# A change to a kernel

A Trainium2 kernel in raw Bass. Each change is traced through the code before it is run; then its result is given, and at the end why.

## The inputs

From the reference program:

~~~python
kernel_name = 'mk_macaron_d1_jaxref_r8_d968ab'
_drawn_inputs = setup_inputs
def setup_inputs(seed: int=0):
    np.random.seed(seed)
    _w = jnp.asarray
    def _L0_attn_setup():
        import jax, jax.numpy as jnp
        import numpy as np
        D_MODEL = 128
        N_HEADS = 4
        N_KV_HEADS = 2
        HEAD_DIM = D_MODEL // N_HEADS
        N_REP = N_HEADS // N_KV_HEADS
        EPS_RMS = 1e-06
        EPS_NORM = 1e-12
        def _rmsnorm(x, w):
            var = jnp.mean(jnp.square(x), axis=-1, keepdims=True)
            return x * jax.lax.rsqrt(var + EPS_RMS) * w
        def _l2norm(x):
            n = jnp.sqrt(jnp.sum(jnp.square(x), axis=-1, keepdims=True))
            return x / jnp.maximum(n, EPS_NORM)
        key = jax.random.key(seed)
        ks = jax.random.split(key, 8)
        B, L = (2, 512)
        s = 0.02
        return {'x': jax.random.normal(ks[0], (B, L, D_MODEL), dtype=jnp.float32), 'norm_w': jnp.ones((D_MODEL,), dtype=jnp.float32), 'Wq': jax.random.normal(ks[1], (D_MODEL, N_HEADS * HEAD_DIM), dtype=jnp.float32) * s, 'Wk': jax.random.normal(ks[2], (D_MODEL, N_KV_HEADS * HEAD_DIM), dtype=jnp.float32) * s, 'Wv': jax.random.normal(ks[3], (D_MODEL, N_KV_HEADS * HEAD_DIM), dtype=jnp.float32) * s, 'Wo': jax.random.normal(ks[4], (N_HEADS * HEAD_DIM, D_MODEL), dtype=jnp.float32) * s, 'gate': jnp.asarray(0.1, dtype=jnp.float32), 'log_temperature': jnp.asarray(np.log(10.0), dtype=jnp.float32)}
    _L0_attn_in = _L0_attn_setup()
    def _L0_ffn_setup():
        import jax, jax.numpy as jnp
        import numpy as np
        DIM = 128
        HIDDEN = 384
        SCALE = 1.0 / 127.0
        def _dequant(w_int, dtype):
            return w_int.astype(dtype) * jnp.asarray(SCALE, dtype)
        key = jax.random.key(seed)
        k_x, k_g, k_u, k_d = jax.random.split(key, 4)
        x = jax.random.normal(k_x, (4, 256, DIM), dtype=jnp.float32)
        w_gate = jax.random.randint(k_g, (HIDDEN, DIM), -127, 128, dtype=jnp.int32)
        w_up = jax.random.randint(k_u, (HIDDEN, DIM), -127, 128, dtype=jnp.int32)
        w_down = jax.random.randint(k_d, (DIM, HIDDEN), -127, 128, dtype=jnp.int32)
        return {'x': x, 'w_gate': w_gate, 'w_up': w_up, 'w_down': w_down}
    _L0_ffn_in = _L0_ffn_setup()
    _d = {'L0_attn_x': _L0_attn_in['x'], 'L0_attn_norm_w': _L0_attn_in['norm_w'], 'L0_attn_Wq': _L0_attn_in['Wq'], 'L0_attn_Wk': _L0_attn_in['Wk'], 'L0_attn_Wv': _L0_attn_in['Wv'], 'L0_attn_Wo': _L0_attn_in['Wo'], 'L0_attn_gate': _L0_attn_in['gate'], 'L0_attn_log_temperature': _L0_attn_in['log_temperature'], 'L0_ffn_w_gate': _L0_ffn_in['w_gate'], 'L0_ffn_w_up': _L0_ffn_in['w_up'], 'L0_ffn_w_down': _L0_ffn_in['w_down']}
    _x0 = _d['L0_attn_x']
    _d['L0_attn_x'] = jax.random.normal(jax.random.fold_in(jax.random.key(seed), 1), (8, 1024, 128), dtype=_x0.dtype)
    del _x0
    return _d
def setup_inputs(seed=0):
    import zlib
    import numpy as np
    out = dict(_drawn_inputs(seed))
    spreads = {'L0_attn_norm_w': (1.0, 0.6)}
    factors = {'L0_attn_Wq': 64.0, 'L0_attn_Wk': 64.0, 'L0_attn_Wv': 64.0, 'L0_attn_Wo': 64.0}
    for name, (base, spread) in spreads.items():
        noise = np.random.default_rng([zlib.crc32(name.encode()), seed]).standard_normal(out[name].shape)
        drawn = base * np.exp(spread * noise) if base else spread * noise
        out[name] = jnp.asarray(drawn.astype(out[name].dtype))
    for name, factor in factors.items():
        out[name] = (out[name] * factor).astype(out[name].dtype)
    return out
~~~

## The kernel

This version passes the check below. Parts that the changes do not touch are left out, as marked.

~~~python
import concourse.bass as bass
from concourse import mybir
from contextlib import ExitStack
dt = mybir.dt
ALU = mybir.AluOpType
ACT = mybir.ActivationFunctionType
AXX = mybir.AxisListType.X
def macaron_kernel(nc, x, norm_w, wq, wk, wv, wo, gate, log_temp, w_gate, w_up, w_down, out):
    f32, f16, bf16, i32 = dt.float32, dt.float16, dt.bfloat16, dt.int32
    P = 128
    B, L, D = x.shape
    HID = w_gate.shape[0]
    NJ = HID // P
# ... lines 14 to 17 left out
    TPC = 4
    CH = TPC * P
    NT = B * L // P
    NC = NT // TPC
# ... lines 22 to 28 left out
    ot = out.rearrange("b l d -> (b l) d").rearrange("(t p) d -> p t d", p=P)
    ctx = ExitStack()
    with ctx:
        def sb(name, shape, d=f32):
            return ctx.enter_context(nc.sbuf_tensor(name, shape, d))
        def sem(name):
            return ctx.enter_context(nc.semaphore(name))
        X = sb("X", [P, NT, D])
# ... lines 37 to 63 left out
        k_ffn = sb("k_ffn", [P, 1])
        k_lim = sb("k_lim", [P, 1])
        k_exp = sb("k_exp", [P, 1])
        k_wo = sb("k_wo", [P, 1])
        gate_t = sb("gate_t", [P, 1])
        lt_t = sb("lt_t", [P, 1])
# ... lines 70 to 76 stand in the diff
        XS = [w_words[:, i * CH:(i + 1) * CH].bitcast(f16).rearrange("p (s t n) -> p s t n", s=2, t=TPC)
              for i in range(2)]
        NW = 1
        WD = sb("WD", [P, NW, P])
        SG = sb("SG", [P, NJ, CH])
        H = [sb(f"H{i}", [P, NJ, CH]) for i in range(2)]
        CUT = CH
        HH = [sb(f"HH{i}", [P, NJ * CH - CUT], f16) for i in range(2)]
        HL = [sb(f"HL{i}", [P, NJ * CH - CUT], f16) for i in range(2)]
# ... lines 86 to 107 left out
        PVS = sb("PVS", [P, 2, CH])
        RD = sb("RD", [P, CH])
# ... lines 110 to 112 left out
        ON = sb("ON", [P, CH])
        OH = sb("OH", [P, CH], f16)
        OL = sb("OL", [P, CH], f16)
        ps = ctx.enter_context(nc.psum_tensor("ps", [P, 8, CH], f32))
        bank = [ps[:, 2 * i:2 * i + 2, :] for i in range(4)]
        G, U = ps[:, 0:NJ, :], ps[:, NJ:2 * NJ, :]
        XP = bank[3][:, 0, :]
        DN = bank[3][:, 1, :].rearrange("p (t d) -> p t d", t=TPC)
        SCORES = bank[0:2]
        PVD = bank[2][:, :, :]
# ... lines 123 to 125 left out
        loads = [(0, 1), (1, 2)] + [(c, c + 2) for c in range(2, NC, 2)]
        s_xin = [sem(f"s_xin{i}") for i in range(len(loads))]
        s_w = [sem(f"s_w{i}") for i in range(3)]
        s_lt, s_gate_in = sem("s_lt"), sem("s_gate_in")
        s_low, s_wtl = sem("s_low"), sem("s_wtl")
        (s_cast, s_wo_in, s_one, s_wready, s_wprep, s_wt, s_wpe, s_kact, s_const, s_hot) = [sem("s_" + n) for n in (
            "cast", "wo_in", "one", "wready", "wprep", "wt", "wpe", "kact", "const", "hot")]
        (s_stat, s_rstd, s_xn, s_xh, s_xl, s_gate, s_up, s_silu, s_h, s_hh, s_hl, s_dn,
         s_res, s_out, s_wd) = [sem("s_" + n) for n in (
            "stat", "rstd", "xn", "xh", "xl", "gate", "up", "silu", "h", "hh", "hl", "dn",
            "res", "out", "wd")]
        (a_stat, a_rstd, a_coef, a_xn, a_y, a_xh, a_xl, a_sq, a_ss, a_inv, a_qn, a_hi, a_h2, a_lo, a_full,
# ... lines 138 to 143 stand in the diff
        def w_part(r):
            lo, hi = w_parts[r]
            return w_bank[r].bitcast(f16).rearrange("p (j n) -> p j n", n=P)[:, 0:hi - lo, :]
        block = ctx.enter_context(nc.Block())
        def drive(eng, step, n, head, tail):
            for i in range(head):
                step(i, i)
            with eng.Fori(0, (n - head - tail) // 2) as it:
                for u in range(2):
                    step(head + u, it * 2 + (head + u))
            for i in range(n - tail, n):
# ... lines 155 to 161 stand in the diff
                    if 0 <= k + off < NC and (op, k + off) not in early:
                        op(k + off, c + off)
            def single(i):
                step(i, i)
                if i in after:
                    after[i]()
            if not loop:
                for i in range(-hi, NC - lo):
                    single(i)
                return
            for i in range(-hi, first):
                single(i)
            with eng.Fori(0, (last - first) // 2) as it:
                for u in range(2):
                    step(first + u, it * 2 + (first + u))
            for i in range(last, NC - lo):
                single(i)
        def tiles(c):
            return X[:, bass.ds(c * TPC, TPC), :] if not isinstance(c, int) else \
                X[:, c * TPC:(c + 1) * TPC, :]
        def tile(c, t):
            if isinstance(c, int):
                return X[:, c * TPC + t, :]
            return X[:, bass.ds(c * TPC + t, 1), :].rearrange("p t d -> p (t d)")
        def o_norm(e, m, first=False):
            e.wait_ge(a_pvc, 2 * m + 2)
            if not first:
                e.wait_ge(a_ol, m)
# ... lines 190 to 195 stand in the diff
            e.wait_ge(a_pvc, 2 * m + 2)
            e.wait_ge(a_ol, m)
# ... lines 198 to 205 stand in the diff
        def o_lo(e, m):
            e.wait_ge(a_oh, m + 1)
            e.tensor_tensor(OL[:, :], ON[:, :], OH[:, :], ALU.subtract).then_inc(a_ol, 1)
        def group(g):
            ph, c = divmod(g, NC)
            return [0, 1, 2, 2, 3, 4][c] if g < 6 else 2 + c // 2 if not ph else NC // 2 + 2 + c // 2
        def loaded(e, c):
            for i, (lo, hi) in enumerate(loads):
                if lo <= c < hi:
                    e.wait_ge(s_xin[i], 16)
        def hidden_16(k):
            return H[k % 2].rearrange("p j n -> p (j n)")[:, CUT:]
        def ffn_dve(e, ph, only=None, after={}, between={}):
            def stats(k, c):
                if ph == 0:
                    loaded(e, c)
                g = c + NC * ph
# ... lines 223 to 227 left out
            def aggregate(k, c):
                e.wait_ge(s_stat, 2 * (c + NC * ph) + 1)
                if ph:
                    e.wait_ge(s_rstd, 3 * group(NC))
# ... lines 232 to 234 left out
            def moments(k, c):
                stats(k, c)
                aggregate(k, c)
            def hidden(k, c):
                g = c + NC * ph
                e.wait_ge(s_silu, g + 1)
                e.wait_ge(s_up, g + 1)
                if k >= 2 or ph:
                    e.wait_ge(s_dn, g - 1)
# ... lines 244 to 257 stand in the diff
                        .then_inc(a_last, 1)
            def x_lo(k, c):
                e.wait_ge(s_xl, c)
                e.wait_ge(s_xh, c + 1)
                e.tensor_tensor(XS[k % 2][:, 1, :, :], XN[k % 2][:, :, :], XS[k % 2][:, 0, :, :],
                                ALU.subtract).then_inc(s_xl, 1)
            if only is not None:
                ops = dict(stats=stats, aggregate=aggregate, moments=moments, hidden=hidden, x_lo=x_lo)
                for name, c in only:
                    ops[name](c, c)
                return
# ... lines 269 to 275 stand in the diff
                g = c + NC * ph
                r = 3 * group(g)
# ... lines 278 to 280 left out
                if ph:
                    e.wait_ge(s_xn, NC)
                e.tensor_tensor(nb, mean, minus[:, 0:n, :], ALU.mult)
                e.tensor_tensor(rs, var, eps_ln[:, 0:n, :], ALU.add).then_inc(s_rstd, 1)
# ... lines 285 to 287 left out
                e.tensor_tensor(nb, nb, rs, ALU.mult).then_inc(s_rstd, 1)
            def rstd_first(k, c):
                rstd(k, c, 1)
            def rstd_pair(k, c):
                if not ph and c in (4, 5):
                    rstd(k, c, 1)
                elif c % 2 == 0:
                    rstd(k, c)
            def x_hi(k, c):
                g = c + NC * ph
# ... lines 298 to 300 left out
            def x_lo(k, c):
                e.wait_ge(s_xh, c + NC * ph + 1)
                if not ph and k == 2:
                    e.wait_ge(s_xl, 2)
# ... lines 305 to 319 stand in the diff
                    ops[name](c, c)
# ... lines 321 to 328 stand in the diff
                e.wait_ge(s_rstd, 3 * group(g) + 3)
                if k >= 2 or ph:
# ... lines 331 to 335 left out
            def x_hi(k, c):
                g = c + NC * ph
# ... lines 338 to 343 left out
            def silu(k, c):
                g = c + NC * ph
                e.wait_ge(s_gate, g + 1)
                if k >= 1 or ph:
# ... lines 348 to 358 stand in the diff
            if only is not None:
                ops = dict(normalise=normalise, x_hi=x_hi, silu=silu)
                for name, c in only:
                    ops[name](c, c)
# ... lines 363 to 373 stand in the diff
                    for a, (wp, xp) in enumerate(passes):
                        i = e.matmul(out[:, j, :], WT[:, wp, w * NJ + j, :], XT[k % 2][:, xp, :],
                                     start=a == 0, stop=a == len(passes) - 1)
                return i
            def gate_(k, c):
                g = c + NC * ph
# ... lines 380 to 382 left out
                if ph == 0 and k == 0:
                    e.wait_ge(s_wt, 1)
                    if low:
                        e.wait_ge(s_wtl, 3)
                if ph and k == 0:
                    e.wait_ge(a_exp, 2 * NG * B)
                products(k, 0, G).then_inc(s_gate, 1)
            def up(k, c):
                g = c + NC * ph
                if k >= 1 or ph:
                    e.wait_ge(s_h, g)
                if ph == 0 and k == 0:
                    e.wait_ge(s_wt, 2)
# ... lines 396 to 413 stand in the diff
                        e.wait_ge(s_hl, g + 1)
                    elif not wp:
# ... lines 416 to 438 stand in the diff
            return i_
        groups = [(qc, i) for qc in range(QCS) for i in range(TPC * (qc + 1))]
        NG = len(groups)
        G0 = TPC
        USES = {0: [("qkv", 0, 0), ("qkv", 0, 1)], 1: [("qkv", 1, 0), ("qkv", 1, 1)],
                3: [("wo", 1)], 8: [("rows", 0)], 10: [("wo", 0)], 11: [("rows", 1)]}
        MOVED = {0: [], 1: [], 3: USES[0], 4: USES[1]}
# ... lines 446 to 450 left out
        def bank_uses(shift):
            def planned(us):
                return [v for u in us
# ... lines 454 to 459 stand in the diff
                  [(k, u) for k in range(B) for g in range(NG) for u in uses_in(k, g)]
            reads = {a_cp: 0, a_free: 0}
            USE = {}
            for n, (k, u) in enumerate(seq):
                s = a_cp if u[0] == "qkv" else a_free
                reads[s] += 1
                USE[k, u] = (n, s, reads[s])
            in_batch = [u for g in range(NG) for u in uses_in(1, g)]
            PER = {a_cp: sum(u[0] == "qkv" for u in in_batch),
                   a_free: sum(u[0] != "qkv" for u in in_batch), a_full: len(in_batch)}
            def home(n):
                return XP if n < 4 else MB[n % 2]
            def at_batch(s, k, b, v):
                return v if k is None or isinstance(b, int) else v + (b - k) * PER[s]
            def await_full(e, k, b, u):
                n = USE[k, u][0]
                e.wait_ge(a_full, at_batch(a_full, k, b, n + 1))
                return home(n)
            def await_read(e, k, b, u):
                n, s, v = USE[k, u]
                e.wait_ge(s, at_batch(s, k, b, v))
            return uses_in, await_full, await_read, seq, USE, home
# ... lines 482 to 488 stand in the diff
                n = width(g)
                G = b * NG + g
                if k * NG + g >= 1:
                    e.wait_ge(a_exp, 2 * G + hp - 1)
                if hp == 0 and i == 0:
                    e.wait_ge((d_u if shift else d_t)[qc], b * 16 + 16)
                diag = i >= TPC * qc
                for h in range(2):
                    o = SCORES[hp][:, h, 0:n]
                    i_ = e.matmul(o, QKT[k % 2][:, i // TPC, NH + hp, i % TPC * P:(i % TPC + 1) * P],
                                  QKT[k % 2][:, qc, 2 * hp + h, CH - n:CH], start=True, stop=True)
                if diag:
                    for h in range(2):
                        i_ = e.matmul(SCORES[hp][:, h, 0:P], ident16[:, :], causal[:, :], start=False,
                                      stop=True, skip_group_check=True)
                i_.then_inc(a_s, 1)
            def weigh(k, b, g):
                qc, i = groups[g]
                n = width(g)
                G = b * NG + g
                e.wait_ge(a_exp, 2 * G + 2)
                again = i == 0 and k * QCS + qc >= 1
                if again:
                    e.wait_ge(a_pvc, 2 * (b * QCS + qc) - 1)
# ... lines 513 to 517 left out
                if again:
                    e.wait_ge(a_pvc, 2 * (b * QCS + qc))
# ... lines 520 to 523 left out
                i_.then_inc(a_pv, 1)
            def use(k, b, u):
                rb = 0 if k is None else b + 1 if u[0] != "wo" else b - u[1]
                n = USE[k, u][0]
                dst = home(n)
# ... lines 529 to 532 left out
                if n >= 4:
                    pk, pu = seq[n - 2]
                    if k is None or isinstance(b, int):
                        await_read(e, pk, pk, pu)
                    else:
                        await_read(e, pk, b + (pk - k), pu)
# ... lines 539 to 558 left out
                else:
                    e.wait_ge(a_ol, rb * 2 + u[1] + 1)
                    i_ = project(e, dst)
                i_.then_inc(a_full, 1)
            if first is not None:
                use(None, None, ("qkv",) + first)
                return
            early = [u for k, u in seq if k is None and u[0] != "qkv" and u[:2] != ("m", 1)]
            late = [u for k, u in seq if k is None and u[0] != "qkv" and u not in early]
            e.wait_ge(a_cp, 4)
            e.wait_ge(s_h, NC)
            if shift:
                e.wait_ge(s_res, NC)
                for u in early:
                    use(None, None, u)
            def keep_running(n):
                for _ in range(n):
                    e.matmul(XP, ident16[:, :], WT[:, 0, 0:4, :].rearrange("p j n -> p (j n)"), start=True,
                             stop=True)
            if not shift:
# ... lines 579 to 581 left out
            if not shift:
                keep_running(5)
            def step(k, b):
                for g in range(NG):
                    if g + 1 < NG:
                        scores(k, b, g + 1, 0)
                        scores(k, b, g + 1, 1)
# ... lines 589 to 594 stand in the diff
                            use(None, None, u)
                    if k == 0 and g == 3:
                        e.wait_ge(s_res, NC)
# ... lines 598 to 603 stand in the diff
            _, await_full, await_read, _, _, _ = bank_uses(shift)
            def exps(k, b, g):
                n = width(g)
                G = b * NG + g
                for hp in range(2):
                    e.wait_ge(a_s, 2 * G + hp + 1)
                    if hp == 0 and k * NG + g >= 2:
                        e.wait_ge(a_pv, G - 1)
                    e.activation(PT[g % 2][:, 2 * hp:2 * hp + 2, 0:n], SCORES[hp][:, :, 0:n], ACT.Exp,
                                 scale=k_exp[:, 0:1]).then_inc(a_exp, 1)
            def x_hi(m, half):
# ... lines 615 to 627 left out
            def squares(kk, m, k, b, half):
                await_read(e, k, b, ("qkv", half, 1))
# ... lines 630 to 634 left out
            def stack_hi(m, half):
                e.wait_ge(a_qn, m + 1)
                if not (isinstance(m, int) and m < 2):
                    e.wait_ge((d_u if shift else d_t)[half], (m - half) * 8)
                e.activation(ST[half][:, :, :, 0, :].rearrange("p h t d -> p t h d"),
                             QN[half][:, :, :, :], ACT.Copy).then_inc(a_hi, 1)
            def pv_out(m, G, first=False):
                e.wait_ge(a_pv, G)
                if not first:
                    e.wait_ge(a_on, m)
                for i in range(2):
                    e.activation(PVS[:, i, :], PVD[:, i, :], ACT.Copy).then_inc(a_pvc, 1)
            if first is not None:
                what, half, *c = first
                if what == "v_out":
                    v_out(0, half, None, None, half, *c)
                elif what == "squares":
                    squares(0, half, None, None, half)
                else:
                    stack_hi(half, half)
# ... lines 655 to 661 stand in the diff
                    if g == 0 and k >= 1:
                        pv_out(b * 2 - 1, b * NG)
                    if g == G0 and k >= 1:
                        pv_out(b * 2, b * NG + G0)
                    if g + 1 < NG:
                        exps(k, b, g + 1)
                    elif k + 1 < B:
                        exps(k + 1, b + 1, 0)
                    if g == 2 and k >= 1:
                        o_hi(e, b * 2 - 1)
                    if g == 8:
                        o_hi(e, b * 2)
                    if k == B - 1 and g in HEAD:
                        ffn_act(e, 1, [("normalise", HEAD[g])])
                    if k == 0 and g == G0 - 1:
                        pv_out(0, G0, True)
                    if k + 1 < B:
                        if k == 0 and g == 1:
                            x_hi(3, 1)
# ... lines 681 to 684 left out
                        if g_ in (5, 6):
                            stack_hi(m0 + (g_ == 6), int(g_ == 6))
                    if k + 2 < B and g in (9, 10):
# ... lines 688 to 694 stand in the diff
                rstds_b(m, q)
            def rstds_a(m, q):
                e.wait_ge(a_stat, 2 * m + 2)
                if not (isinstance(m, int) and m < 4):
                    e.wait_ge(a_y, m - 3)
                e.tensor_tensor(rv[q], AMV[q][:, :, 1], eps_ln[:, 0, :], ALU.add).then_inc(a_coef, 1)
                e.wait_ge(a_coef, 5 * m - 9)
                e.tensor_tensor(RMS[q], rv[q], eps_rms[:, :], ALU.mult).then_inc(a_coef, 1)
                e.wait_ge(a_coef, 5 * m - 8)
                e.tensor_tensor(RMS[q], RMS[q], AMV[q][:, :, 1], ALU.add)
                e.tensor_tensor(rv[q], rv[q], nhalf[:, 0, :], ALU.pow).then_inc(a_coef, 1)
            def rstds_b(m, q):
                e.wait_ge(a_coef, 5 * m - 7)
                e.tensor_tensor(RMS[q], RMS[q], nhalf[:, 0, :], ALU.pow).then_inc(a_rstd, 1)
                e.tensor_tensor(A1[q], rv[q], one[:, :], ALU.add).then_inc(a_coef, 1)
                e.tensor_tensor(B1[q], rv[q], AMV[q][:, :, 0], ALU.mult).then_inc(a_coef, 1)
# ... lines 711 to 713 left out
            def x_lo(m, half):
# ... lines 715 to 718 left out
                e.tensor_tensor(AS[half][:, 1, :, :], AN[half][:, :, :], AS[half][:, 0, :, :],
                                ALU.subtract).then_inc(a_xl, 1)
            def stack_lo(m, half):
# ... lines 722 to 725 left out
                e.tensor_tensor(ST[half][:, NH:NQK, :, 1, :], qn[:, NH:NQK, :, :],
                                ST[half][:, NH:NQK, :, 0, :], ALU.subtract).then_inc(a_lo, 1)
# ... lines 728 to 734 left out
            def step(k, b):
                m0 = 2 * (b + 1)
                nxt = k + 1 < B
# ... lines 738 to 758 left out
        def att_dve(e, shift, first=None):
            _, await_full, await_read, _, _, _ = bank_uses(shift)
            def stats(m, c, q):
                if isinstance(m, int) and m < 4:
                    e.wait_ge(s_res, m + 1)
# ... lines 764 to 775 left out
            def normalise(m, c, q, part=(0, TPC)):
# ... lines 777 to 796 left out
            def sums(m, half):
                e.wait_ge(a_sq, m + 1)
                e.tensor_reduce(SS[half][:, :, :], SQ[:, :, :].rearrange("p t (h d) -> p t h d", d=HD),
                                AXX, ALU.add).then_inc(a_ss, 1)
                e.wait_ge(a_ss, 2 * m + 1)
                e.tensor_scalar(SS[half][:, :, :], SS[half][:, :, :], 1.0 / (QSCALE * QSCALE), k_lim[:, 0:1],
                                ALU.mult, ALU.max).then_inc(a_ss, 1)
            def root(done, n, S2, Y, T, rounds=(0, 3)):
                if rounds[0] == 0:
                    e.tensor_scalar(Y.bitcast(i32), S2.bitcast(i32), -0.5, float(0x5f3759df), ALU.mult,
                                    ALU.add).then_inc(done, 1)
                for r in range(*rounds):
                    e.wait_ge(done, n + 3 * r + 1)
                    e.scalar_tensor_tensor(T, Y, -0.5, S2, ALU.mult, ALU.mult).then_inc(done, 1)
                    e.wait_ge(done, n + 3 * r + 2)
                    e.tensor_tensor(T, T, Y, ALU.mult).then_inc(done, 1)
                    e.wait_ge(done, n + 3 * r + 3)
                    e.scalar_tensor_tensor(Y, T, 1.5, Y, ALU.add, ALU.mult).then_inc(done, 1)
# ... lines 815 to 817 left out
            def first_factors(part):
# ... lines 819 to 821 left out
                if part == 0:
                    e.wait_ge(a_stat, 4)
                    e.wait_ge(s_wtl, 3)
                    e.tensor_scalar(V1[:, 0, :, :], var, LN_EPS, None, ALU.add).then_inc(a_fac, 1)
# ... lines 826 to 836 left out
                e.tensor_tensor(B4[:, 0:2, :], Y[:, 0, :, :], mean, ALU.mult).then_inc(a_fac, 1)
# ... lines 838 to 853 left out
            def rows(m, k, b, half):
# ... lines 855 to 860 left out
                await_read(e, k, b, ("m", half, NH - 1, TPC - 1, half))
# ... lines 862 to 865 left out
                e.tensor_scalar(st[0], MN[:, :, :], -1.0, None, ALU.mult).then_inc(a_mx, 1)
# ... lines 867 to 869 left out
            def wo_out(k, b, u, c):
                src = await_full(e, k, b, u).rearrange("p (t d) -> p t d", t=TPC)
                e.scalar_tensor_tensor(tiles(c), src, k_wo[:, 0:1], tiles(c), ALU.mult, ALU.add)\
                    .then_inc(a_free, 1)
# ... lines 874 to 907 left out
            def step(k, b):
                m0 = (b + 1) * 2
                nxt = k + 1 < B
# ... lines 911 to 916 left out
                if not nxt:
                    ffn_dve(e, 1, [("moments", c) for c in range(4)])
                if later:
                    stats(m0 + 3, m0 + 3, q + 1)
                if nxt:
# ... lines 922 to 924 left out
                if k >= 1:
                    wo_out(k, b, ("wo", 1), b * 2 - 1)
                if nxt:
# ... lines 928 to 931 left out
                if nxt:
# ... lines 933 to 936 left out
                if later:
                    normalise(m0 + 2, m0 + 2, q)
                    normalise(m0 + 3, m0 + 3, q + 1)
                if nxt:
# ... lines 941 to 953 stand in the diff
        def by_heat(e, att, hot, rest=lambda: None):
            with e.If(hot < 1):
                att(e, False)
                rest()
            with e.Else():
                att(e, True)
                rest()
        def turn_ffn(e, ph, c):
            g = c + NC * ph
# ... lines 963 to 975 left out
        def turn(e, shift):
# ... lines 977 to 980 left out
            def qk(m):
                e.wait_ge(a_lo, m + 1)
                e.wait_ge(a_h2, m + 1)
                if m // QCS >= 2:
                    e.wait_ge(a_exp, (m // QCS - 1) * 2 * NG)
# ... lines 986 to 997 left out
        def _(e):
            e.dma_start(X[:, 0:TPC, :], xt[:, 0:TPC, :]).then_inc(s_xin[0], 16)
# ... lines 1000 to 1004 left out
            e.dma_start(X[:, TPC:2 * TPC, :], xt[:, TPC:2 * TPC, :]).then_inc(s_xin[1], 16)
            for c in range(NC):
                if 2 + c < len(loads):
                    lo, hi = loads[2 + c]
                    e.dma_start(X[:, lo * TPC:hi * TPC, :], xt[:, lo * TPC:hi * TPC, :])\
# ... lines 1010 to 1013 left out
            hot = is_hot(e)
            def store(c):
                e.wait_ge(s_res, NC + c + 1)
                e.dma_start(ot[:, c * TPC:(c + 1) * TPC, :], X[:, c * TPC:(c + 1) * TPC, :])\
                    .then_inc(s_out, 16)
            def finish():
# ... lines 1020 to 1028 stand in the diff
            e.memset(ident16[:, :], 0.0)
            e.memset(ident32[:, :], 0.0)
            e.memset(causal[:, :], 0.0)
# ... lines 1032 to 1047 left out
            ffn_pool(e, 0, [("rstd_first", 0), ("x_lo", 0), ("rstd_first", 1)])
            def down_weights():
                e.wait_ge(s_wtl, 3)
                e.tensor_tensor(WD[:, :, :], WT[:, 0, 2 * NJ:2 * NJ + NW, :],
                                WT[:, 1, 2 * NJ:2 * NJ + NW, :], ALU.add).then_inc(s_wd, 1)
            def first(*stages):
# ... lines 1054 to 1062 left out
        def _(e):
# ... lines 1064 to 1067 left out
            e.dma_start(qkvo[:, NQKV:], wo).then_inc(s_wo_in, 16)
            e.dma_start(lt_t[:, :], bass.AP(log_temp.tensor, 0, on_all)).then_inc(s_lt, 16)
            e.dma_start(gate_t[:, :], bass.AP(gate.tensor, 0, on_all)).then_inc(s_gate_in, 16)
            e.wait_ge(s_const, 1)
            e.activation(warm[:, :], eps_ln[:, 0, 0:1], ACT.Exp)
            ffn_act(e, 0, [("normalise", 0)])
            e.wait_ge(s_cast, 2)
            ffn_act(e, 0, [("x_hi", 0)])
# ... lines 1076 to 1078 left out
            def weights_out(r):
                e.wait_ge(s_wpe, 3 + r)
                lo, hi = w_parts[r]
                e.activation(w16[:, lo:hi, :], w_part(r), ACT.Copy).then_inc(s_wt, 1)
            weights_out(0)
            ffn_act(e, 0, [("normalise", 1), ("x_hi", 1)])
            weights_out(1)
            e.wait_ge(s_wready, 1)
            ffn_act(e, 0, [("silu", 0)])
            hot = is_hot(e)
            def first(*stages):
                return lambda: [att_act(e, False, stage) for stage in stages]
            ffn_act(e, 0, None, {13: first(("v_out", 0, 0), ("v_out", 0, 1), ("squares", 0)),
                                 14: first(("v_out", 1, 0)),
                                 15: first(("stack_hi", 0), ("v_out", 1, 1), ("squares", 1))})
            e.activation(warm[:, :], lt_t[:, :], ACT.Exp)
            att_act(e, False, ("stack_hi", 1))
            e.wait_ge(s_wready, 2)
# ... lines 1097 to 1102 stand in the diff
            n = [0]
            def link(i):
                n[0] += 1
                i.then_inc(s_one, 1)
                e.wait_ge(s_one, n[0])
            ffn_dve(e, 0, [("moments", 0)])
            def cast(lo, hi):
                return e.tensor_copy(w_flt[:, lo:hi, :], w_int[:, lo:hi, :]).then_inc(s_cast, 1)
# ... lines 1111 to 1118 left out
            link(e.tensor_scalar(qkvo[:, 0:NQKV], qkvo[:, 0:NQKV], normw[:, 0:1], None, ALU.mult))
# ... lines 1120 to 1126 left out
            ffn_dve(e, 0, [("moments", 1)])
# ... lines 1128 to 1132 left out
            e.tensor_scalar(m4[:, 3:4], m4[:, 2:3], 2.0, None, ALU.mult).then_inc(s_wprep, 1)
# ... lines 1134 to 1139 left out
            def k_values():
# ... lines 1141 to 1144 left out
                e.tensor_scalar(k_ffn[:, :], k_ffn[:, :], pw[:, 1:2], None, ALU.mult).then_inc(s_wready, 1)
# ... lines 1146 to 1159 left out
            def low_parts():
                for r in range(2, 5):
                    e.wait_ge(s_wpe, 3 + r)
                    lo, hi = w_parts[r]
                    e.tensor_copy(w16[:, lo:hi, :], w_part(r)).then_inc(s_wtl, 1)
# ... lines 1165 to 1170 left out
            def weights_low():
                e.tensor_tensor(QKVO[:, 1, :], qkvo[:, :], QKVO[:, 0, :], ALU.subtract)
                link(e.tensor_scalar(k_lim[:, :], ipw[:, 2:3], ipw[:, 2:3], None, ALU.mult))
            def weights_factors():
                e.wait_ge(s_gate_in, 16)
                e.tensor_scalar(k_wo[:, :], gate_t[:, :], pw[:, 2:3], pw[:, 3:4], ALU.mult, ALU.mult)
                e.tensor_scalar(k_lim[:, :], k_lim[:, :], (L2_MIN / QSCALE) ** 2, 1e-37, ALU.mult, ALU.max)
                e.tensor_scalar(k_exp[:, :], k_exp[:, :], 1.0 / (QSCALE * QSCALE), None, ALU.mult)\
# ... lines 1179 to 1184 left out
            def weights_and_rows():
                weights_low()
                rows("normalise", 0, (0, 2))()
            def factors_and_rows():
                weights_factors()
                rows("stats", 2)()
            ffn_dve(e, 0, None, {-3: low_parts, -2: lambda: ffn_dve(e, 0, [("hidden", 0)]), NC - 1: stage("second")},
                    {3: rows("stats", 0), 4: rows("stats", 1), 5: weights_scaled,
                     6: rows("factors", 0), 7: rows("factors", 1),
                     8: weights_and_rows, 9: rows("normalise", 0, (2, 4)),
                     10: rows("normalise", 1), 11: factors_and_rows, 12: rows("stats", 3),
                     13: stage("sums"), 14: stage("unit"), 15: stage("stack")})
# ... lines 1197 to 1206 stand in the diff
            e.wait_ge(s_const, 2)
            e.wait_ge(s_wprep, 1)
            e.matmul(bank[0][0:4, 0, 0:P], colmax[:, 0:4], ident32[:, :], is_transpose=True,
# ... lines 1210 to 1216 left out
            low = e.value_load(loflag[0:1, 0:1], min_val=0, max_val=1)
            blocks = [(s, j) for s in range(2) for j in range(3 * NJ)]
            def turn_weights(parts):
                for r in parts:
# ... lines 1221 to 1223 left out
                    elif r >= 2:
                        e.wait_ge(s_wt, r - 1)
                    dst = w_bank[r].bitcast(f16)
                    for a, (s, j) in enumerate(blocks[slice(*w_parts[r])]):
                        i = e.transpose(dst[:, a * P:(a + 1) * P], w_nat[:, s, j, :], ident16[:, :])
                    i.then_inc(s_wpe, 1)
            turn_weights((0, 1))
            hot = is_hot(e)
            def first_projection(*part):
                def project_in():
                    e.wait_ge(s_wready, 2)
                    att_pe(e, False, part)
                return project_in
            def program(has_low):
                if has_low:
                    turn_weights((2, 3, 4))
                ffn_pe(e, 0, has_low, [("gate", 0)])
                if not has_low:
                    turn_weights((2,))
                ffn_pe(e, 0, has_low, [("up", 0)])
                if not has_low:
# ... lines 1245 to 1251 stand in the diff
                program(1)
_INS = ["L0_attn_x", "L0_attn_norm_w", "L0_attn_Wq", "L0_attn_Wk", "L0_attn_Wv", "L0_attn_Wo",
        "L0_attn_gate", "L0_attn_log_temperature", "L0_ffn_w_gate", "L0_ffn_w_up", "L0_ffn_w_down"]
# ... lines 1255 to 1272 left out
~~~

## The check

Each version is built for the chip and then run in the instruction-level simulator with its race detector on. The run must end, and the outputs must be finite and agree with the reference within bounds. A version can fail by a data race, a semaphore race, a deadlock, NaN or inf, wrong values, a read of memory that it has not written, or a refusal by the build. The simulator fills memory that was never written with NaN and refuses most reads of bytes that still belong to an earlier tile.

## Change 1, to the kernel above

~~~diff
--- before.py
+++ after.py
@@ -70,7 +70,7 @@
         bns = sb("bns", [P, TPC, 6])
         MV = sb("MV", [P, NC, TPC, 2])
         RS, NB = [sb(n, [P, NC, TPC]) for n in ("RS", "NB")]
-        NE = 6
+        NE = 10
         XN = [sb(f"XN{i}", [P, TPC, P]) for i in range(2)]
         XT = [sb(f"XT{i}", [P, 2, CH], f16) for i in range(2)]
         w_words = w_int.rearrange("p j n -> p (j n)")
@@ -138,6 +138,7 @@
          a_free, a_cp, a_s, a_exp, a_pv, a_pvc, a_rd, a_on, a_oh, a_ol, a_mx, a_last) = [sem("a_" + n) for n in (
             "stat", "rstd", "coef", "xn", "y", "xh", "xl", "sq", "ss", "inv", "qn", "hi", "h2", "lo",
             "full", "free", "cp", "s", "exp", "pv", "pvc", "rd", "on", "oh", "ol", "mx", "last")]
+        s_half = sem("s_half")
         a_xh0, a_fac = sem("a_xh0"), sem("a_fac")
         d_f, d_x, d_t, d_u = [[sem(f"{n}{i}") for i in range(2)] for n in ("d_f", "d_x", "d_t", "d_u")]
         w16 = WT[:, :, :, :].rearrange("p s j n -> p (s j) n")
@@ -155,7 +156,7 @@
                 step(i, i)
         def pipeline(eng, ops, early=(), after={}, loop=False, end=0):
             lo, hi = min(o for o, _ in ops), max(o for o, _ in ops)
-            first, last = 2 - lo, NC - hi - 2 - end
+            first, last = 8 - lo, NC - hi - 2 - end
             first += (last - first) % 2
             def step(k, c):
                 for off, op in ops:
@@ -190,6 +191,21 @@
             e.reciprocal(RD[:, :], PVS[:, 1, :]).then_inc(a_rd, 1)
             e.wait_ge(a_rd, m + 1)
             e.tensor_tensor(ON[:, :], PVS[:, 0, :], RD[:, :], ALU.mult).then_inc(a_on, 1)
+        def last_pv_out(e):
+            e.wait_ge(a_pv, B * NG)
+            e.wait_ge(a_on, 2 * B - 1)
+            for i in range(2):
+                e.tensor_copy(PVS[:, i, :], PVD[:, i, :]).then_inc(a_pvc, 1)
+        def last_norm(e):
+            m = 2 * B - 1
+            e.wait_ge(a_rd, m + 1)
+            e.tensor_tensor(ON[:, :], PVS[:, 0, :], RD[:, :], ALU.mult).then_inc(a_on, 1)
+        def last_split(e):
+            m = 2 * B - 1
+            e.wait_ge(a_on, m + 1)
+            e.tensor_copy(OH[:, :], ON[:, :]).then_inc(a_oh, 1)
+            e.wait_ge(a_oh, m + 1)
+            e.tensor_tensor(OL[:, :], ON[:, :], OH[:, :], ALU.subtract).then_inc(a_ol, 1)
         def last_reciprocal(e, half):
             m = 2 * B - 1
             cols = slice(half * CH // 2, (half + 1) * CH // 2)
@@ -198,8 +214,6 @@
             i = e.reciprocal(RD[:, cols], PVS[:, 1, cols])
             if half:
                 i.then_inc(a_rd, 1)
-                e.wait_ge(a_rd, m + 1)
-                e.tensor_tensor(ON[:, :], PVS[:, 0, :], RD[:, :], ALU.mult).then_inc(a_on, 1)
         def o_hi(e, m):
             e.wait_ge(a_on, m + 1)
             e.activation(OH[:, :], ON[:, :], ACT.Copy).then_inc(a_oh, 1)
@@ -244,14 +258,33 @@
                 e.scalar_tensor_tensor(H[k % 2][:, :, :], SG[:, :, :], k_isilu[:, 0:1], U,
                                        ALU.mult, ALU.mult).then_inc(s_h, 1)
             def residual(k, c):
+                if ph and k in (NC - 3, NC - 2):
+                    return
+                if ph and k == NC - 1:
+                    for half in range(2):
+                        residual_of(c, DN, 2 * half, 2 * half + 2)
+                    return
+                residual_of(c, DN)
+            def residual_of(c, dn, lo=0, hi=TPC):
                 e.wait_ge(s_dn, c + NC * ph + 1)
-                e.scalar_tensor_tensor(tiles(c), DN, k_ffn[:, 0:1], tiles(c),
-                                       ALU.mult, ALU.add).then_inc(s_res, 1)
+                x_ = tiles(c)[:, lo:hi, :]
+                e.scalar_tensor_tensor(x_, dn[:, lo:hi, :], k_ffn[:, 0:1], x_, ALU.mult, ALU.add).then_inc(s_res, 1)
             def amid(k, c):
                 if k in between:
                     between[k]()
+            def last_h_hi(k, c):
+                if ph and k == NC - 2:
+                    e.wait_ge(s_h, c + NC * ph + 1)
+                    e.tensor_copy(HH[k % 2][:, :], hidden_16(k)).then_inc(s_hh, 1)
+            def last_h_lo(k, c):
+                if ph and k == NC - 1:
+                    residual_of(c - 2, DN)
+                    e.wait_ge(s_hh, c + NC * ph + 1)
+                    e.tensor_tensor(HL[k % 2][:, :], hidden_16(k), HH[k % 2][:, :], ALU.subtract)\
+                        .then_inc(s_hl, 1)
+                    residual_of(c - 1, XP.rearrange("p (t d) -> p t d", t=TPC))
             def last_wo_out(k, c):
-                if ph and k == 1:
+                if ph and k == 8:
                     e.wait_ge(a_last, 1)
                     e.scalar_tensor_tensor(tiles(2 * B - 1), XP.rearrange("p (t d) -> p t d", t=TPC),
                                            k_wo[:, 0:1], tiles(2 * B - 1), ALU.mult, ALU.add)\
@@ -269,7 +302,7 @@
             early = [(op, c) for c in range(NE if ph else 4)
                      for op in (stats, aggregate)]
             early += [(hidden, 0)]
-            pipeline(e, [(0, hidden), (0, amid), (6, stats), (0, last_wo_out), (-1, residual), (6, aggregate)],
+            pipeline(e, [(0, hidden), (0, last_h_hi), (0, amid), (6, stats), (0, last_wo_out), (-1, residual), (6, aggregate), (0, last_h_lo)],
                      early, after)
         def ffn_pool(e, ph, only=None, after={}, between={}):
             def rstd(k, c, n=2):
@@ -305,15 +338,14 @@
                 e.tensor_tensor(XS[k % 2][:, 1, :, :], XN[k % 2][:, :, :], XS[k % 2][:, 0, :, :],
                                 ALU.subtract).then_inc(s_xl, 1)
             def h_lo(k, c):
+                if ph and k == NC - 1:
+                    return
                 e.wait_ge(s_hh, c + NC * ph + 1)
                 e.tensor_tensor(HL[k % 2][:, :], hidden_16(k), HH[k % 2][:, :], ALU.subtract)\
                     .then_inc(s_hl, 1)
             def amid(k, c):
                 if k in between:
                     between[k]()
-            def last_o_lo(k, c):
-                if ph and k == 1:
-                    o_lo(e, 2 * B - 1)
             if only is not None:
                 ops = dict(rstd=rstd, rstd_first=rstd_first, x_hi=x_hi, x_lo=x_lo)
                 for name, c in only:
@@ -321,8 +353,8 @@
                 return
             early = [(rstd_pair, 0), (x_lo, 0), (x_lo, 1)]
             if ph:
-                early = [(rstd_pair, c) for c in range(NE)] + [(x_lo, c) for c in range(3)]
-            pipeline(e, [(0, last_o_lo), (3, x_lo), (0, amid), (0, h_lo), (5, rstd_pair)], early, after)
+                early = [(rstd_pair, c) for c in range(6)] + [(x_lo, c) for c in range(3)]
+            pipeline(e, [(3, x_lo), (0, amid), (0, h_lo), (5, rstd_pair)], early, after)
         def ffn_act(e, ph, only=None, between={}):
             def normalise(k, c):
                 g = c + NC * ph
@@ -348,11 +380,10 @@
                     e.wait_ge(s_h, g)
                 e.activation(SG[:, :, :], G, ACT.Silu, scale=k_silu[:, 0:1]).then_inc(s_silu, 1)
             def h_hi(k, c):
+                if ph and k == NC - 2:
+                    return
                 e.wait_ge(s_h, c + NC * ph + 1)
                 e.activation(HH[k % 2][:, :], hidden_16(k), ACT.Copy).then_inc(s_hh, 1)
-            def last_o_hi(k, c):
-                if ph and k == 1:
-                    o_hi(e, 2 * B - 1)
             def amid(k, c):
                 if k in between:
                     between[k]()
@@ -363,11 +394,11 @@
                 return
             early = [(normalise, 0), (normalise, 1), (x_hi, 0), (x_hi, 1), (silu, 0)]
             if ph:
-                early += [(normalise, 2), (normalise, 3), (x_hi, 2)]
-            pipeline(e, [(0, silu), (0, last_o_hi), (3, normalise), (3, x_hi), (0, amid),
+                early += [(normalise, 2), (x_hi, 2)]
+            pipeline(e, [(0, silu), (3, normalise), (3, x_hi), (0, amid),
                          (0, h_hi)],
                      early)
-        def ffn_pe(e, ph, low, only=None, after={}):
+        def ffn_pe(e, ph, low, only=None, after={}, banks_read=None):
             def products(k, w, out):
                 passes = [(0, 0), (0, 1)] + [(1, 0)] * low
                 for j in range(NJ):
@@ -396,18 +427,30 @@
                 if ph and k == 0:
                     e.wait_ge(a_pvc, 4 * B)
                 products(k, 1, U).then_inc(s_up, 1)
+                if ph and k == NC - 1:
+                    down_of(k - 2, c - 2)
             def down(k, c):
+                if not (ph and k == NC - 3):
+                    down_of(k, c)
+            def down_of(k, c):
                 g = c + NC * ph
                 e.wait_ge(s_h, g + 1)
-                if k >= 1 or ph:
+                if ph and k == 0:
+                    banks_read()
+                if ph and k == NC - 2:
+                    e.wait_ge(a_last, 2)
+                elif ph and k == NC - 1:
+                    e.wait_ge(s_res, g - 1)
+                elif k >= 1 or ph:
                     e.wait_ge(s_res, g)
+                dn = XP.rearrange("p (t d) -> p t d", t=TPC) if ph and k == NC - 2 else DN
                 if ph == 0 and k == 0:
                     e.wait_ge(s_wtl, 1)
                     e.wait_ge(s_wd, 1)
                 full = [(t, j) for j in range(NW) for t in range(TPC) if j * CH + t * P < CUT]
                 split = [(t, j) for j in range(NJ) for t in range(TPC) if j * CH + t * P >= CUT]
                 for n, (t, j) in enumerate(full):
-                    e.matmul(DN[:, t, :], H[k % 2][:, j, t * P:(t + 1) * P], WD[:, j, :],
+                    e.matmul(dn[:, t, :], H[k % 2][:, j, t * P:(t + 1) * P], WD[:, j, :],
                              start=n == 0, stop=False, skip_group_check=True)
                 for hp, wp in [(0, 0), (0, 1)][:1 + low] + [(1, 0)]:
                     if hp:
@@ -416,23 +459,26 @@
                         e.wait_ge(s_hh, g + 1)
                     for t, j in split:
                         o = j * CH + t * P - CUT
-                        i = e.matmul(DN[:, t, :], (HH, HL)[hp][k % 2][:, o:o + P],
+                        i = e.matmul(dn[:, t, :], (HH, HL)[hp][k % 2][:, o:o + P],
                                      WT[:, wp, 2 * NJ + j, :], start=False, stop=hp == 1,
                                      skip_group_check=True)
                 i.then_inc(s_dn, 1)
             def last_wo(k, c):
-                if ph and k == 1:
-                    e.wait_ge(a_ol, 2 * B)
-                    project(e, XP).then_inc(a_last, 1)
+                if ph and 4 <= k < 8:
+                    if k == 4:
+                        e.wait_ge(a_ol, 2 * B)
+                    i = project(e, XP, (k - 4,))
+                    if k == 7:
+                        i.then_inc(a_last, 1)
             if only is not None:
                 ops = dict(gate=gate_, up=up)
                 for name, c in only:
                     ops[name](c, c)
                 return
-            early = [] if ph else [(gate_, 0), (up, 0)]
+            early = [(gate_, 0)] if ph else [(gate_, 0), (up, 0)]
             pipeline(e, [(1, gate_), (-1, down), (0, last_wo), (1, up)], early, after, True, 0 if ph else 2)
-        def project(e, dst):
-            for t in range(TPC):
+        def project(e, dst, ts=range(TPC)):
+            for t in ts:
                 for a, (o_, wp) in enumerate([(OH, 0), (OL, 0), (OH, 1)]):
                     i_ = e.matmul(dst[:, t * P:(t + 1) * P], o_[:, t * P:(t + 1) * P],
                                   QKVO[:, wp, NQKV:], start=a == 0, stop=a == 2)
@@ -454,6 +500,8 @@
                         for v in ([u] if u[0] != "rows" else row_uses(u[1]) if shift else [])]
             def uses_in(k, g):
                 us = MOVED.get(g, USES.get(g, [])) if k == 0 else USES.get(g, [])
+                if k == B - 1 and g >= NG - 2:
+                    us = USES[10] if g == NG - 1 else []
                 return planned([u for u in us if not (u[0] != "wo" and k == B - 1)
                                 and not (u == ("wo", 1) and k == 0)])
             seq = [(None, u) for u in planned(FIRST) + planned(LATE)] + \
@@ -482,7 +530,7 @@
         def width(g):
             qc, i = groups[g]
             return CH - max(0, i - TPC * qc) * P
-        def att_pe(e, shift, first=None):
+        def att_pe(e, shift, first=None, head=None):
             uses_in, _, await_read, seq, USE, home = bank_uses(shift)
             def scores(k, b, g, hp):
                 qc, i = groups[g]
@@ -589,6 +637,8 @@
                     elif k + 1 < B:
                         scores(k + 1, b + 1, 0, 0)
                         scores(k + 1, b + 1, 0, 1)
+                    else:
+                        head()
                     weigh(k, b, g)
                     if k == 0 and g == 0:
                         for u in late:
@@ -598,6 +648,8 @@
                     for u in uses_in(k, g):
                         use(k, b, u)
             drive(e, step, B, 1, 3)
+        def projections_read(e, shift):
+            await_read = bank_uses(shift)[2]
             for i in (1, 0):
                 await_read(e, B - 1, B - 1, ("wo", i))
         def att_act(e, shift, first=None):
@@ -655,7 +707,7 @@
                 return
             x_hi(2, 0)
             exps(0, 0, 0)
-            HEAD = {5: 0, 6: 1, 8: 2, 10: 3}
+            HEAD = {5: 0, 6: 1, 8: 2}
             def step(k, b):
                 m0 = 2 * (b + 1)
                 for g in range(NG):
@@ -688,7 +740,6 @@
                         x_hi(m0 + 2 + (g == 10), int(g == 10))
             drive(e, step, B, 1, 3)
             e.activation(warm[:, :], lt_t[:, :], ACT.Silu)
-            pv_out(B * 2 - 1, B * NG)
         def att_pool(e, first=None):
             def rstds(m, q):
                 rstds_a(m, q)
@@ -941,13 +992,16 @@
                     rows(m0, k, b, 0)
                 if not nxt:
                     ffn_dve(e, 1, [("moments", c) for c in range(4, NE)])
-                wo_out(k, b, ("wo", 0), b * 2)
+                if nxt:
+                    wo_out(k, b, ("wo", 0), b * 2)
                 if later:
                     add_norm(m0 + 2, m0 + 2, q)
                     add_norm(m0 + 3, m0 + 3, q + 1)
                 if nxt:
                     rows(m0 + 1, k, b, 1)
             drive(e, step, B, 1, 3)
+            last_pv_out(e)
+            wo_out(B - 1, B - 1, ("wo", 0), 2 * B - 2)
         def is_hot(e):
             e.wait_ge(s_hot, 1)
             return e.value_load(hotflag[0:1, 0:1], min_val=0, max_val=1)
@@ -1020,9 +1074,12 @@
                 for c in range(NC + 4):
                     if c < NC:
                         turn_ffn(e, 1, c)
-                    if c >= 4:
+                    if 4 <= c < NC + 3:
                         store(c - 4)
+                e.wait_ge(s_res, 2 * NC + 1)
+                e.dma_start(ot[:, NT - 2:NT, :], X[:, NT - 2:NT, :]).then_inc(s_out, 16)
                 e.wait_ge(s_out, NC * 16)
+                e.wait_ge(s_half, 16)
             by_heat(e, turn, hot, finish)
         @block.gpsimd
         def _(e):
@@ -1097,6 +1154,8 @@
             def finish():
                 ffn_act(e, 1, [("silu", 0)])
                 ffn_act(e, 1)
+                e.wait_ge(s_res, 2 * NC)
+                e.dma_start(ot[:, NT - 4:NT - 2, :], X[:, NT - 4:NT - 2, :]).then_inc(s_half, 16)
             by_heat(e, att_act, hot, finish)
         @block.vector
         def _(e):
@@ -1197,10 +1256,10 @@
             stage("third")()
             hot = is_hot(e)
             def finish():
+                ffn_dve(e, 1, [("hidden", 0)])
                 last_reciprocal(e, 0)
-                ffn_dve(e, 1, [("hidden", 0)])
-                last_reciprocal(e, 1)
-                ffn_dve(e, 1)
+                ffn_dve(e, 1, None, {}, {1: lambda: last_reciprocal(e, 1), 2: lambda: last_norm(e),
+                                            3: lambda: last_split(e)})
             by_heat(e, att_dve, hot, finish)
         @block.tensor
         def _(e):
@@ -1245,7 +1304,12 @@
                     turn_weights((3, 4))
                 ffn_pe(e, 0, has_low, None, {11: first_projection(0, 0), 12: first_projection(0, 1),
                                              13: first_projection(1, 0), 14: first_projection(1, 1)})
-                by_heat(e, att_pe, hot, lambda: ffn_pe(e, 1, has_low))
+                def head():
+                    ffn_pe(e, 1, has_low, [("gate", 0)])
+                def attention(e_, shift):
+                    att_pe(e_, shift, None, head)
+                    ffn_pe(e_, 1, has_low, None, {}, lambda: projections_read(e_, shift))
+                by_heat(e, attention, hot)
             with e.If(low < 1):
                 program(0)
             with e.Else():
~~~

### Trace

1. Hunks in order.
 - `NE = 10`: more phase-1 `moments` run inside attention.
 - New semaphore `s_half`.
 - `pipeline`: `first` becomes `8 - lo`, which matters only for the looped PE.
 - `last_pv_out`, `last_norm`, `last_split`: the last PVS, ON, OH, OL work moves to the vector engine (`a_pvc`, `a_on`, `a_oh`, `a_ol`).
 - `last_reciprocal` loses its ON product.
 - `residual` splits: chunks 13 and 14 move into `last_h_lo`, chunk 15 is done in halves (`s_res` up to 33).
 - `last_h_hi` and `last_h_lo`: HH of chunk 14 and HL of chunk 15 move to vector (`s_hh`, `s_hl`). Act `h_hi(14)` and pool `h_lo(15)` return at once.
 - `last_wo_out` moves to k=8, with `last_wo` spread over k=4..7 into XP.
 - `down`: chunk 13 is issued inside `up(15)`, chunk 14 goes to XP, chunk 15 to DN.
 - `uses_in` moves batch 7's `("wo", 0)` to g=11. `head()` issues phase-1 `gate_(0)` before the last `weigh`.
 - `projections_read` is called at `down(0)`. Stores: 15 full ones, two halves of chunk 15.

2. Sizes: B=8, NC=16, NT=64, QCS=2, NG=4+8=12, CH=512, CUT=512, so HH and HL hold 1536-512=1024 columns. PSUM: G is banks 0-2, U is 3-5, XP is 6, DN is 7, PVD is 4-5, SCORES are 0-3. No SBUF buffer grows.

3. PE loop: lo=-1, hi=1, so `first`=9 and phase 1 has `last`=13, giving two trips over steps 9..12. Traced k is 9, 10; `down` sees 8, 9 and `gate_`/`up` see 10, 11. No special case (k=0, 4..7, 13..15) lies there. In phase 0, `last`=11 gives one trip, and `after` keys 11..14 are single steps.

4. Head: does `gate_(0)` overwrite scores still being read? It waits `a_exp` for 2*12*8=192, and Act issues the last exps at g=10 of batch 7. Those need `a_pv` of 94, supplied before `weigh(11)`. No cycle shows. `up(0)` waits `a_pvc` 32, which now includes vector's two copies out of PVD; U may then overwrite banks 4-5.

5. `a_pvc` now has two writers. Vector waits `a_on` for 15 first; ON of m=14 was made only after `a_pvc` reached 30, so Act's increments are all in. `last_reciprocal` waits `a_pvc` 32 and `a_ol` 15, so RD and ON are free. `last_norm` waits `a_rd` 16 and `last_split` waits `a_on` 16, then `a_oh` 16. Is OH still being read by the m=14 projection? Vector's `wo_out(..., ("wo", 0), 14)` waited `a_full` for that projection, and it stands earlier on the same queue.

6. Last projection: vector `last_split` is at amid 3 and PE waits `a_ol` 16 at step 4. Vector step 3 needs `s_up` 20 (PE step 2) and `s_dn` 18 (`down(1)`, PE step 2), so there is no cycle. `last_wo_out` at step 8 waits `a_last` 1, incremented at PE step 7. `down_of(14)` waits `a_last` 2 before it writes XP. `stats(15)` follows at step 9; the waits in the body of `stats` are left out, so its same-engine order after `last_wo_out` is not judged.

7. Stores: vector's `s_res` reaches 29 with chunk 12, 30 with 13, 31 with 14, 32 and 33 with the halves of 15. `store(14)` waits 31, the scalar store waits 32 for tiles 60-61, sync waits 33 for tiles 62-63. `s_out` gets 15*16+16=256=NC*16. These counts agree.

8. The tail for deadlock. PE step 14: `gate_(15)`, `up(15)` (waits `s_h` 31), `down_of(13)` (waits `s_res` 29). Vector `hidden(15)` waits `s_dn` 30, which that `down_of(13)` gives. PE step 15: `down(14)`. PE step 16: `down(15)` waits `s_res` 30, from `residual_of(13)` at vector step 15. `residual_of(14)` follows HL(15) and waits `s_dn` 31. All progress.

9. `s_hh` with two writers: could vector's increment for 14 precede Act's for 13? `hidden(14)` waits `s_silu` 31, the inc of `silu(14)`, issued after `h_hi(13)` on Act. The Trainium skill gives ScalarE's queue as strict FIFO, so 30 is already in. Act's `h_hi(15)` waits `s_h` 32, whose `hidden(15)` follows `last_h_hi(14)` on vector. This handover is ordered.

10. `s_hl` with two writers: pool issues `h_lo(14)` after `e.wait_ge(s_hh, 31)` and takes `s_hl` from 30 to 31. Vector `last_h_lo(15)` increments the same `s_hl`. PE's `down_of(14)` waits `e.wait_ge(s_hl, g + 1)`, that is 31, before reading HL[0]. What makes vector's increment come after pool's?
 - `hidden(15)` waits `s_silu` 32, `s_up` 32, `s_dn` 30. The first comes through `silu(15)`, which waits `s_gate` 32 and `s_h` 31; the second through `up(15)`, which waits `s_h` 31; the third is `down_of(13)`, which needs `s_hl` 30 only.
 - `residual_of(13)` waits `s_dn` 30.
 - `e.wait_ge(s_hh, 32)` comes from Act's `h_hi(15)`, which waits `s_h` 32.
 - Then HL[1] is written and `s_hl` incremented. The wait on `s_dn` 31, which would imply pool's work, belongs to `residual_of(14)`, after that increment.

11. Could a left-out line supply the order? The opening lines of `gate_` are hidden, but `gate_(15)` is issued at PE step 14 and uses chunk 15's XT, whose `x_lo(15)` is at pool step 12, before pool's `h_lo(14)` at step 14. The bodies of `hidden`, `silu`, `h_hi`, `h_lo`, `last_h_lo` and the tail of `down_of` are printed and name no later pool result.

12. So with `s_hl` at 30, two unordered increments exist, pool's for HL[0] and vector's for HL[1], and the PE's wait for 31 can be met by either. If vector's lands first, PE reads HL[0] for chunk 14 while pool is still writing it. Usually pool starts sooner: its 1024-column subtract begins when `s_hh` is 31, while vector must first do `hidden(15)` and await Act's `h_hi(15)`. Values would then probably be right, but the order rests on timing only.

13. Weighing: the handovers of `a_pvc`, `a_ol`, `s_hh` and the store counts close; the one of `s_hl` does not. The forecast is a semaphore race on `s_hl` at `down_of(14)`; the data race on HL[0] is its consequence. The remaining doubt is whether the detector accepts a run in which pool is in fact first, and the left-out waits.

Verdict before the run: it fails with a semaphore race (chance of passing: 30 in 100).

### Result

The version failed with a semaphore race.

~~~text
SemaphoreRace: DVE (I-5141) increments semaphore 136:s_hl from 31 to 32 and is not ordered after PE (I-10334)'s wait for it >= 31, which can be met by Pool (I-1113) (incremented it to 31) and also by this update: on hardware the wait may pass after either.
~~~

## Trying a fix

Steps 10 and 12 found this: DVE's increment of `s_hl` from 31 to 32 is `last_h_lo(15)`, Pool's to 31 is `h_lo(14)`, and PE's wait for 31 is in `down_of(14)`. Vector needs a wait for Pool's 31 before its own increment.

~~~diff
--- before.py
+++ after.py
@@ -280,4 +280,5 @@
                 if ph and k == NC - 1:
                     residual_of(c - 2, DN)
+                    e.wait_ge(s_hl, c + NC * ph)
                     e.wait_ge(s_hh, c + NC * ph + 1)
                     e.tensor_tensor(HL[k % 2][:, :], hidden_16(k), HH[k % 2][:, :], ALU.subtract)\
~~~

The new wait is for 31, so DVE's increment to 32 follows every increment that PE's wait counts. Pool's `h_lo(14)` needs only `s_hh` at 31, given earlier by `last_h_hi(14)`, so no cycle appears. The handovers of `s_hh`, `a_pvc`, `a_oh` and `a_ol` are already ordered. The remaining risk is a second fault that the stopped run hid, likely around left-out waits or the spread last projection. Chance of passing: 77 in 100.

The patched version passed the check.

The run confirms that the added wait removes the race and brings no deadlock; the patched version was not run on a chip. It cures the fault by ordering vector's increment after Pool's. It gives up an overlap: vector's HL subtract for chunk 15 now also waits for Pool's subtract for chunk 14. "needs only `s_hh` at 31" is too narrow: Pool's in-order queue also puts `x_lo(15)` before `h_lo(14)`.

## Why change 1 failed

For a wait for at least a count, an increment that the wait did not count is safe if it is ordered after the wait, or after the increments that the wait counted. Before the change Pool alone incremented `s_hl` in phase 1, through `h_lo`, so its queue order kept the counts apart. After the change vector's increment for chunk 15 was ordered neither after Pool's for chunk 14 nor after PE's wait for 31.

A run on a chip could go wrong: engines synchronise only through semaphores, the Trainium skill's architecture overview says, so PE could read `HL[0]` while Pool writes it. No run shows wrong values.

The trace in hindsight. Steps 10 and 12 decided it. The message settles step 13's doubt, since the checker objected although Pool came first in that run, which also fits step 12's guess that Pool usually leads. One detail of step 1 is false: the last ON product did not move to the vector engine, because `last_reciprocal` already ran it there and it only moved into `last_norm`. Steps 6 and 11 named left-out lines, in `stats` and `gate_`; the decision did not need them, and the patched version passed with those lines unchanged.

To carry over. When one iteration of a counted producer moves to another engine, check that its increment is ordered after the other engine's earlier increments, as `s_hh` is in step 9, or after every wait for the smaller count; otherwise either engine's increment can meet that wait.
